# A change to a kernel

A Trainium2 kernel in raw Bass. Each change is traced through the code before it is run; then its result is given, and at the end why.

## The inputs

From the reference program:

~~~python
kernel_name = 'mk_recurrent_d2_jaxref_r8_7eb036'
~~~

The reference program's inputs, by name, type and shape:

~~~text
L0_attn_x: float32 [32, 256, 128]
L0_attn_Wq: float32 [128, 128]
L0_attn_Wk: float32 [128, 128]
L0_attn_Wv: float32 [128, 128]
L0_attn_Wo: float32 [128, 128]
L0_ffn_centroids: float32 [8, 128]
L0_ffn_ln_g: float32 [8, 128]
L0_ffn_ln_b: float32 [8, 128]
L0_ffn_W1: float32 [8, 128, 512]
L0_ffn_b1: float32 [8, 512]
L0_ffn_W2: float32 [8, 512, 128]
L0_ffn_b2: float32 [8, 128]
L1_attn_w_r: float32 [128, 128]
L1_attn_w_k: float32 [128, 128]
L1_attn_w_v: float32 [128, 128]
L1_attn_w_g: float32 [128, 128]
L1_attn_w_o: float32 [128, 128]
L1_attn_time_maa_k: float32 [128]
L1_attn_time_maa_v: float32 [128]
L1_attn_time_maa_r: float32 [128]
L1_attn_time_maa_g: float32 [128]
L1_attn_time_decay: float32 [16]
L1_attn_time_faaaa: float32 [16]
L1_attn_ln_g: float32 [128]
L1_attn_ln_b: float32 [128]
L1_ffn_gate_w: float32 [128, 8]
L1_ffn_gate_b: float32 [8]
L1_ffn_w1: float32 [8, 128, 512]
L1_ffn_b1: float32 [8, 512]
L1_ffn_w2: float32 [8, 512, 128]
L1_ffn_b2: float32 [8, 128]
~~~

## The kernel

This version passes the check below. Parts that the changes do not touch are left out, as marked.

~~~python
from collections import namedtuple
from contextlib import ExitStack
import concourse.bass as bass
from concourse import mybir
ALU = mybir.AluOpType
ACT = mybir.ActivationFunctionType
F32 = mybir.dt.float32
I32 = mybir.dt.int32
U32 = mybir.dt.uint32
AX = mybir.AxisListType
P = 128
B, L, D = 32, 256, 128
TOK = B * L
NT = TOK // P
GT = 4
G = NT // GT
GW = GT * P
E, F = 8, 512
FC = F // P
HEADS, HN = 16, 8
SLOT = 256
HALVES = SLOT // P
CHOICES = (1, 2)
TILES = tuple(TOK * c // SLOT + E - 1 for c in CHOICES)
# ... lines 25 to 38 left out
ENGINES = 5
# ... lines 40 to 44 left out
CREDIT = 2
# ... lines 46 to 58 left out
C_MAA = C_CENT + E
C_GNG = C_MAA + 4
C_GNB = C_GNG + 1
# ... lines 62 to 72 left out
def program(nc, a, out):
    with ExitStack() as ctx:
# ... lines 75 to 81 left out
        S = sb("S", [P, NT, D])
# ... lines 83 to 85 left out
        COLS = sb("COLS", [P, P])
        IDENT = sb("IDENT", [P, P])
# ... lines 88 to 91 left out
        EPSC = sb("EPSC", [P, 3])
# ... lines 93 to 102 left out
        WA = sb("WA", [P, 4, D])
        WT = sb("WT", [P, 5, D])
# ... lines 105 to 114 left out
        WTS = sb("WTS", [P, 3, NT])
# ... lines 116 to 132 left out
        PS = ctx.enter_context(nc.psum_tensor("PS", [P, 8, 512], F32))
# ... lines 134 to 138 left out
        phase_done = sem("phase_done")
# ... lines 140 to 154 left out
        tiles_made = sem("tiles_made")
# ... lines 156 to 183 left out
        RW = some("a1", "xs_in0 xs_in1 turned xt_made mix_steps mixed kv_proj r_proj g_made k_kept v_kept r_kept "
                        "g_kept kv_made kv_added chunk_steps prod_made red_made gn_steps sq_made "
                        "sd_in sd_made yn_made yt_made ya_made yg_made s_made s_kept pad_zeroed")
        def rounds(eng, first, count, body, ways=2, turns=1):
# ... lines 188 to 191 left out
        def tile_rounds(eng, first, end, body):
            start = first
            while start < WB or (end - start) % WB:
                body(start, start % WB, start // WB)
                start += 1
            rounds(eng, start, end - start, body, WB)
        def hold(eng, s, value):
            eng.wait_ge(s, value)
            eng.sem_inc(passed, 1)
        def arrive(sp):
            sp.sem_inc(phase_done, 1)
        def barrier(eng, n):
            eng.drain().then_inc(phase_done, 1)
            eng.wait_ge(phase_done, ENGINES * n)
        def row(arr, g, j):
            return arr[:, bass.ds(g * GT + j, 1), :].rearrange("p a d -> p (a d)")
        def grp(arr, g):
            return arr[:, bass.ds(g * GT, GT), :]
# ... lines 210 to 228 left out
        N_SM = t3(12, NT)
        MEAN, VAR, SD, RS, NB = 0, 5, 7, 9, 11
# ... lines 231 to 247 left out
        F_D = [t4(HALVES, ROW) for _ in range(WB)]
# ... lines 249 to 252 left out
        F_PAR = [t4(FC + 2) for _ in range(2)]
# ... lines 254 to 260 left out
        M_SM = [t7(9, PT) for _ in range(4)]
# ... lines 262 to 271 left out
        R_G = [t6(GW) for _ in range(2)]
        R_P = [t6(1024), B2[:].rearrange("p e d -> p (e d)")]
        R_Y = [t6(GW) for _ in range(2)]
        R_SQ = t6(GW)
        R_YN = t6(GT, D)
        R_XX = R_YN.rearrange("p a b -> p (a b)")
        R_YG = WA[:].rearrange("p a d -> p (a d)")
        R_SM = t6(4, 64)
# ... lines 280 to 295 left out
        def sp_recurrence(sp):
            def load(i, par, use):
                hold(sp, RW.turned, i + 1)
                sp.dma_start(R_XS[par], grp(XN, i)).then_inc((RW.xs_in0, RW.xs_in1)[par], 16)
# ... lines 300 to 306 left out
        def sp_experts(sp, la):
            f = FF[la]
            def load(t, q, use):
# ... lines 310 to 316 left out
                sp.wait_ge(f.h_made, t + CREDIT - WB + 1)
                load_hidden(sp, la, e, q)
                sp.wait_ge(f.y_made, t + CREDIT - WB + 1)
# ... lines 320 to 330 left out
        def all_stored(sp, la):
            f = FF[la]
            sp.wait_ge(f.y_out0, 16 * HALVES * ((TILES[la] + 1) // 2))
            sp.wait_ge(f.y_out1, 16 * HALVES * (TILES[la] // 2))
        def sp_fetch_y(sp):
            def fetch(g):
                q = g % YB
                if g >= YB:
                    sp.wait_ge(CB[1].u_made, g - YB + CREDIT + 1)
# ... lines 340 to 386 left out
        def pe_norm(pe):
            s = LNS
            def turn(i):
                pe.wait_ge(s.xn_made, i + 1)
                if i >= 2:
                    pe.wait_ge(s.xt_made, i - 1)
                for j in range(PT):
                    last = pe.transpose(PS[:, 2 * (i % 2) + j // GT, j % GT * P:(j % GT + 1) * P],
                                        XN[:, i * PT + j, :], IDENT[:])
                last.then_inc(s.xn_turned, 1)
# ... lines 397 to 415 left out
        def pe_linear_attention(pe):
            def turn(g):
                pe.wait_ge(N0.xn_made, g + 1)
                if g >= LEAD:
                    pe.wait_ge(N0.lg_kept, g)
                for j in range(GT):
                    last = pe.transpose(PS[:, TURN_BANKS[g], j * P:(j + 1) * P], XN[:, g * GT + j, :], IDENT[:])
                last.then_inc(AT.turned, 1)
# ... lines 424 to 473 left out
            def turn_back(g):
                pe.wait_ge(AT.out_made, g + 1)
                pe.wait_ge(AT.s_kept, g)
                for j in range(GT):
                    last = pe.transpose(PS[:, 7, j * P:(j + 1) * P], A_O[:, j, :], IDENT[:])
                last.then_inc(AT.o_turned, 1)
            def final(g):
                pe.wait_ge(AT.ot_kept, g + 1)
                for j in range(GT):
                    last = pe.matmul(PS[:, 7, j * D:(j + 1) * D], A_OT[:, j * P:(j + 1) * P], WA[:, 3, :],
                                     start=True, stop=True)
                last.then_inc(AT.s_made, 1)
            def body(g):
# ... lines 487 to 492 left out
                if g > 0:
                    turn_back(g - 1)
                if g + LEAD < G:
                    turn(g + LEAD)
# ... lines 497 to 499 left out
                if g > 0:
                    final(g - 1)
                if g + LEAD < G:
                    logits(g + LEAD)
            turn(0)
            pe.wait_ge(cols_kept, 1)
            logits(0)
            turn(1)
            turn(2)
# ... lines 509 to 511 left out
            logits(2)
            turn(3)
            logits(3)
            for g in range(G):
# ... lines 516 to 522 stand in the diff
            pe.sem_inc(f.y_made, CREDIT)
            loads = LOADS_BEFORE[la]
            def turn(t, q, use):
                par = q % 2
                if la == 0:
                    pe.wait_ge(E0.scaled, t + 1)
                else:
                    pe.wait_ge(rows_in[q], 16 * (loads[q] + use + 1))
                pe.wait_ge(f.xf_made, t + 1)
                rows = F_D[q][:, :, 0:D] if la else F_Z[par]
                for h in range(HALVES):
                    last = pe.transpose(PS[:, par, h * P:(h + 1) * P], rows[:, h, :], IDENT[:])
                last.then_inc(f.turned, 1)
            def hidden(t, q, use):
                par = q % 2
                pe.wait_ge(w_in[q], 32 * (loads[q] + use + 1))
                pe.wait_ge(f.xf_made, t + CREDIT + 1)
                pe.wait_ge(f.hid_made, t + 1)
                for c in range(FC):
                    last = pe.matmul(PS[:, 2 + 2 * par + c // 2, (c % 2) * SLOT:(c % 2 + 1) * SLOT],
                                     F_W1[q][:, c * P:(c + 1) * P], F_X[par], start=True, stop=True)
                last.then_inc(f.h_made, 1)
            def result(t, q, use):
                par = q % 2
                pe.wait_ge(f.hid_made, t + CREDIT + 1)
                pe.wait_ge(f.y_kept if la else E0.summed, t + 1)
                for h in range(HALVES):
                    for c in range(FC):
                        last = pe.matmul(PS[:, 6 + par, h * D:(h + 1) * D], F_H[par][:, c, h * P:(h + 1) * P],
                                         F_W2[q][:, c, :], start=(c == 0), stop=(c == FC - 1))
                last.then_inc(f.y_made, 1)
            def body(t, q, use):
# ... lines 555 to 564 stand in the diff
        def pe_recurrence(pe):
            xs_in = (RW.xs_in0, RW.xs_in1)
            pe.sem_inc(RW.turned, CREDIT)
            def turn(g, par, use):
                pe.wait_ge(xs_in[par], 16 * (use + 1))
                pe.wait_ge(RW.xt_made, g)
                if not (isinstance(g, int) and g < 2):
                    pe.wait_ge(RW.g_kept, g - 1)
                for j in range(GT):
                    last = pe.transpose(PS[:, 0, j * P:(j + 1) * P], R_XS[par][:, j, :], IDENT[:])
                last.then_inc(RW.turned, 1)
            def project_kvr(g, first=False):
# ... lines 577 to 579 left out
                if not first:
                    pe.wait_ge(RW.yg_made, g - 2)
                    pe.wait_ge(RW.yn_made, g - 2)
                    pe.wait_ge(RW.s_kept, g - 3 + CREDIT)
                for i in range(3):
                    for j in range(GT):
                        last = pe.matmul(PS[:, 1 + i, j * D:(j + 1) * D], R_MIX[:, i, j * P:(j + 1) * P],
                                         WT[:, i, :], start=True, stop=True)
# ... lines 588 to 590 left out
            def project_g(g):
                pe.wait_ge(RW.xt_made, g + 2 if not isinstance(g, int) or g + 2 <= G else G)
                pe.matmul(PS[:, 0, :], WT[:, 3, :], R_MIX[:, 3, :], start=True, stop=True).then_inc(RW.g_made, 1)
            def chunk(g, par, c):
# ... lines 595 to 599 left out
                for h in range(4):
                    kv = KV[par].rearrange("p (h t q) -> p h t q", t=GT, q=64)[:, 4 * c + h, :, :]
                    ps = PS[:, 4 + 2 * (c % 2) + h // 2, (h % 2) * 256:(h % 2 + 1) * 256]
                    pv = ps.rearrange("p (t q) -> p t q", q=64)
                    pe.matmul(pv, TOEP[:, 4 * c + h, 0:P], kv, start=True, stop=False)
# ... lines 605 to 610 stand in the diff
                pe.wait_ge(RW.k_kept, g + 3 if not isinstance(g, int) or g + 3 <= G else G)
                pe.wait_ge(RW.kv_added, g + 3 if not isinstance(g, int) or g + 3 <= G else G)
                for j in range(GT):
                    last = pe.transpose(PS[:, 1, j * P:(j + 1) * P], R_YN[:, j, :], IDENT[:])
                last.then_inc(RW.yt_made, 1)
            def final(g):
                pe.wait_ge(RW.yg_made, g + 1)
                pe.wait_ge(RW.v_kept, g + 4 if not isinstance(g, int) or g + 4 <= G else G)
                for j in range(GT):
                    last = pe.matmul(PS[:, 2, j * D:(j + 1) * D], R_YG[:, j * P:(j + 1) * P], WT[:, 4, :],
                                     start=True, stop=True)
                last.then_inc(RW.s_made, 1)
            def body(g, par, use, has=(1, 1, 1, 1)):
# ... lines 624 to 630 left out
                if has[0]:
                    final(g - 2)
                if has[3]:
                    turn(g + 2, par, use + 1)
# ... lines 635 to 637 left out
                if has[1]:
                    turn_back(g - 1)
            turn(0, 0, 0)
            turn(1, 1, 0)
            pe_ranks(pe)
            project_kvr(0, True)
# ... lines 644 to 651 stand in the diff
            rounds(eng, 2, G - 4, body, turns=2)
            body(G - 2, (G - 2) % 2, (G - 2) // 2, (1, 1, 1, 0))
            body(G - 1, (G - 1) % 2, (G - 1) // 2, (1, 1, 0, 0))
        def act_merge(act):
            s = LNS
            def root(i):
                act.wait_ge(s.var_made, i + 1)
                nc.scalar.activation(M_SM[i % 4][:, 6, :], M_SM[i % 4][:, 5, :], ACT.Sqrt).then_inc(s.sd_made, 1)
            def apply(i):
                act.wait_ge(s.rs_made, i + 1)
                for j in range(PT):
                    last = nc.scalar.activation(XN[:, i * PT + j, :], X[:, i * PT + j, :], ACT.Identity,
                                                scale=M_SM[i % 4][:, 7, j:j + 1], bias=M_SM[i % 4][:, 8, j:j + 1])
                last.then_inc(s.xn_made, 1)
            def keep(i):
# ... lines 667 to 669 left out
                nc.scalar.activation(M_T[i % 2].rearrange("p (b a) c -> p b (a c)", b=2),
                                     PS[:, 2 * (i % 2):2 * (i % 2) + 2, :], ACT.Copy).then_inc(s.xt_made, 1)
# ... lines 672 to 680 left out
        def act_linear_attention(act):
            def root(b):
                tiles = slice(BATCHES[b][0] * GT, BATCHES[b][1] * GT)
                act.wait_ge(N0.var_made, b + 1)
                nc.scalar.activation(N_SM[:, SD:SD + 2, tiles], N_SM[:, VAR:VAR + 2, tiles], ACT.Sqrt
                                     ).then_inc(N0.sd_made, 1)
            def normalize(g):
                act.wait_ge(N0.rs_made, batch_of(g) + 1)
                for j in range(g * GT, (g + 1) * GT):
                    last = nc.scalar.activation(XN[:, j, :], X[:, j, :], ACT.Identity, scale=N_SM[:, RS, j:j + 1],
                                                bias=N_SM[:, NB, j:j + 1])
                last.then_inc(N0.xn_made, 1)
# ... lines 693 to 708 left out
            def exps(g, par):
# ... lines 710 to 712 left out
                nc.scalar.activation(A_VA[par][:, :, 0:D], kv[:, :, 1, :], ACT.Copy).then_inc(AT.v_made, 1)
                nc.scalar.activation(A_E2.rearrange("p a b -> p (a b)"), PS[:, 1, :], ACT.Exp
                                     ).then_inc(AT.eq_made, 1)
            def keep_out(g):
                act.wait_ge(AT.o_turned, g + 1)
                nc.scalar.activation(A_OT, PS[:, 7, :], ACT.Copy).then_inc(AT.ot_kept, 1)
            def keep_s(g):
                act.wait_ge(AT.s_made, g + 1)
                nc.scalar.activation(S[:, g * GT:(g + 1) * GT, :], PS[:, 7, :].rearrange("p (a d) -> p a d", d=D), ACT.Copy
                                     ).then_inc(AT.s_kept, 1)
            def decays(heads):
                act.wait_ge(lw_made, 2)
                act.wait_ge(expo_made, 1)
                for h in heads:
                    nc.scalar.activation(TOEP[:, h, :], EXPO, ACT.Exp, scale=LW[:, h:h + 1]).then_inc(exp_made, 1)
            def body(g):
# ... lines 729 to 736 left out
                if g + LEAD + 1 < G:
                    normalize(g + LEAD + 1)
# ... lines 739 to 747 left out
            nc.scalar.activation(COLS[:], PS[:, 7, 0:P], ACT.Copy).then_inc(cols_kept, 1)
            normalize(0)
            root(1)
            keep_turned(0)
            normalize(1)
            normalize(2)
# ... lines 754 to 758 left out
            normalize(3)
# ... lines 760 to 762 left out
            normalize(4)
            keep_logits(3)
            for g in range(G):
# ... lines 766 to 772 stand in the diff
                act.wait_ge(rows_in[q], 16 * (use + 1))
                act.wait_ge(f.turned, t + 1)
                for h in range(HALVES):
                    last = nc.scalar.activation(F_Z[q % 2][:, h, :], F_D[q][:, h, 0:D], ACT.Identity,
                                                scale=F_D[q][:, h, D + 1:D + 2])
                last.then_inc(E0.scaled, 1)
            def hidden(t, q):
                par = q % 2
                act.wait_ge(f.h_made, t + CREDIT + 1)
                act.wait_ge(f.par_made, t + 1)
                act.wait_ge(f.y_made, t + 1)
                for c in range(FC):
                    last = nc.scalar.activation(
                        F_H[par][:, c, :], PS[:, 2 + 2 * par + c // 2, (c % 2) * SLOT:(c % 2 + 1) * SLOT],
                        func, bias=F_PAR[par][:, c:c + 1])
                last.then_inc(f.hid_made, 1)
            def silu(t, q):
                act.wait_ge(E0.summed, t + CREDIT + 1)
                nc.scalar.activation(F_Y[q % 2], F_Y[q % 2], ACT.Silu).then_inc(f.y_kept, 1)
            def both(t, q, use):
                scale(t + 2, (q + 2) % WB, use + (q + 2) // WB)
# ... lines 794 to 800 stand in the diff
                scale(t, t, 0)
            hidden(0, 0)
            tile_rounds(act, 1, n - 2, both)
            for t in (n - 2, n - 1):
                hidden(t, t % WB)
                silu(t - 1, (t - 1) % WB)
            silu(n - 1, (n - 1) % WB)
        def act_combine(act):
            b = CB[1]
            def first_choice(g, q, use):
                act.wait_ge(got[q], GOT_BEFORE + 16 * CHOICES[1] * (use + 1))
                act.wait_ge(b.u_made, g + CREDIT - 1)
                for j in range(GT):
                    last = nc.scalar.activation(PS[:, q % 2, j * D:(j + 1) * D], C_Y[q][:, j, :], ACT.Identity,
                                                scale=WTS[:, 0, bass.ds(g * GT + j, 1)])
                last.then_inc(w0_made, 1)
            def silu(g, par):
                act.wait_ge(b.u_made, g + CREDIT + 1)
                act.wait_ge(b.post_steps, g + CREDIT - 1)
                nc.scalar.activation(PS[:, C_SILU + par, :], PS[:, C_TOTAL + par, :], ACT.Silu).then_inc(b.silu_made, 1)
            def body(g, q, use):
                first_choice(g, q, use)
# ... lines 823 to 825 left out
            act.wait_ge(b.u_made, CREDIT)
# ... lines 827 to 832 left out
        def act_recurrence(act):
            def keep_turned(g, par):
                act.wait_ge(RW.turned, g + CREDIT + 1)
                nc.scalar.activation(R_XT[par][:, :, 1:L + 1], PS[:, 0, :].rearrange("p (s t) -> p s t", s=2),
                                     ACT.Copy).then_inc(RW.xt_made, 1)
            def keep_kvr(g, par):
# ... lines 839 to 841 left out
                for ps, dst, s in ((1, R_K, RW.k_kept), (2, R_V, RW.v_kept), (3, R_R[par], RW.r_kept)):
                    if ps == 3:
                        act.wait_ge(RW.r_proj, g + 1)
                    nc.scalar.activation(dst.rearrange("p (h t n) -> p t h n", t=GT, n=HN),
                                         PS[:, ps, :].rearrange("p (t h n) -> p t h n", t=GT, n=HN),
                                         ACT.Copy).then_inc(s, 1)
            def gates(g, par, first=False):
                act.wait_ge(RW.g_made, g + 1)
                if not first:
                    act.wait_ge(RW.yg_made, g - 1)
                nc.scalar.activation(R_G[par], PS[:, 0, :], ACT.Silu).then_inc(RW.g_kept, 1)
            def squares(g, par):
                act.wait_ge(RW.red_made, 4 * g + 4)
                nc.scalar.activation(R_SQ, R_Y[par], ACT.Square).then_inc(RW.sq_made, 1)
            def roots(g):
                act.wait_ge(RW.sd_in, g + 1)
                nc.scalar.activation(R_SM[:, 2, :], R_SM[:, 1, :], ACT.Sqrt, scale=1.0 / HN,
                                     bias=EPSC[:, 2:3]).then_inc(RW.sd_made, 1)
            def affine(g):
# ... lines 861 to 866 stand in the diff
                                     ).then_inc(RW.s_kept, 1)
            def body(g, par, use, has=(1, 1, 1, 1)):
                if has[1]:
# ... lines 870 to 874 left out
                if has[0]:
                    keep_s(g - 2)
                if has[3]:
                    keep_turned(g + 2, par)
                if has[1]:
                    affine(g - 1)
                if has[2]:
                    gates(g + 1, 1 - par, not has[1])
            act.sem_inc(RW.s_kept, CREDIT)
            keep_turned(0, 0)
            keep_turned(1, 1)
            keep_kvr(0, 0)
            gates(0, 0, True)
            all_groups(act, body)
# ... lines 889 to 896 stand in the diff
                v.tensor_tensor(sm[:, 0, :], st[:, :, 1], st[:, :, 4], ALU.add).then_inc(s.ln_steps, k.one())
                v.tensor_tensor(sm[:, 1, :], st[:, :, 1], st[:, :, 4], ALU.subtract)
                v.tensor_tensor(sm[:, 2, :], st[:, :, 2], st[:, :, 5], ALU.add).then_inc(s.ln_steps, k.one())
            def squares():
                v.wait_ge(s.ln_steps, k.all())
                v.scalar_tensor_tensor(out=sm[:, 3, :], in0=sm[:, 1, :], scalar=D / 4.0, in1=sm[:, 1, :],
                                       op0=ALU.mult, op1=ALU.mult).then_inc(s.ln_steps, k.one())
                v.tensor_scalar(sm[:, 0, :], sm[:, 0, :], 0.5, None, ALU.mult).then_inc(s.ln_steps, k.one())
# ... lines 905 to 907 left out
            def variance():
                v.wait_ge(s.ln_steps, k.all())
                v.tensor_scalar(sm[:, 5, :], sm[:, 4, :], 1.0 / D, LN_EPS, ALU.mult, ALU.add
                                ).then_inc(s.var_made, 1)
            return sums, squares, both, variance
        def dve_norm(v):
# ... lines 914 to 920 left out
            def variances(b):
# ... lines 922 to 932 left out
                v.tensor_scalar(sm[MEAN], sm[0], 0.5, None, ALU.mult).then_inc(s.ln_steps, k.one())
# ... lines 934 to 937 left out
                v.tensor_scalar(sm[VAR], sm[4], 1.0 / D, LN_EPS, ALU.mult, ALU.add).then_inc(s.rt_steps, kr.one())
# ... lines 939 to 941 left out
            def scales(b):
                tiles = slice(BATCHES[b][0] * GT, BATCHES[b][1] * GT)
                sm = [N_SM[:, i, tiles] for i in range(12)]
                v.wait_ge(s.sd_made, b + 1)
                v.reciprocal(N_SM[:, RS:RS + 2, tiles], N_SM[:, SD:SD + 2, tiles]).then_inc(s.rt_steps, kr.one())
# ... lines 947 to 977 left out
            def slots(p):
# ... lines 979 to 987 left out
                v.tensor_tensor(D_EQ[:, tiles, :], ranks, D_OH[:, p, PT:2 * PT, :], ALU.mult).then_inc(s.ranks_read, 1)
# ... lines 989 to 1011 left out
        def dve_merge(v, choose):
            b, s = CB[0], LNS
            k = Steps(s.ln_steps, 6)
            def gate(i):
                v.wait_ge(got[i % YB], 16 * (i // YB + 1))
                v.tensor_tensor(M_Y[i], M_Y[i], pair(S, i), ALU.mult).then_inc(b.post_steps, 1)
# ... lines 1018 to 1028 left out
            def inverses(i):
                v.wait_ge(s.sd_made, i + 1)
                v.reciprocal(M_SM[i % 4][:, 7, :], M_SM[i % 4][:, 6, :]).then_inc(b.u_steps, 1)
            def shifts(i):
                sm = M_SM[i % 4]
                v.wait_ge(b.u_steps, i + 1)
                v.scalar_tensor_tensor(out=sm[:, 8, :], in0=sm[:, 0, :], scalar=-1.0, in1=sm[:, 7, :],
                                       op0=ALU.mult, op1=ALU.mult).then_inc(s.rs_made, 1)
            def logits(i):
                v.wait_ge(s.logits_made, i + 1)
                v.tensor_tensor(pair(LG, i), PS[:, 4 + i % 2, 0:PT * E].rearrange("p (t e) -> p t e", e=E),
                                GB[:].unsqueeze(1).to_broadcast([P, PT, E]), ALU.add).then_inc(s.lg_kept, 1)
# ... lines 1041 to 1057 left out
        def dve_route(v):
# ... lines 1059 to 1078 left out
            def chosen():
# ... lines 1080 to 1113 left out
            def tiles():
# ... lines 1115 to 1118 left out
                v.tensor_copy(TE[:], TEF[:]).then_inc(tiles_made, 1)
            names = "choose chosen weights running_totals begins slots tiles"
            return namedtuple("Route", names)(choose, chosen, weights, running_totals, begins, slots, tiles)
        def dve_linear_attention(v):
# ... lines 1123 to 1143 left out
            def divide(g):
# ... lines 1145 to 1148 left out
                v.reciprocal(A_DD, A_DD).then_inc(AT.out_steps, ko.one())
# ... lines 1150 to 1154 left out
            def body(g):
# ... lines 1156 to 1183 left out
                if 8 <= g < 12:
                    for h in range(4 * (g - 8), 4 * (g - 7)):
                        v.wait_ge(toep_cut, h + 1)
                        v.scalar_tensor_tensor(out=TOEP[:, h, 0:P], in0=IDENT[:], scalar=TU[:, h:h + 1],
                                               in1=TOEP[:, h, 0:P], op0=ALU.mult, op1=ALU.add)
# ... lines 1189 to 1205 left out
            for g in range(G):
                body(g)
            wv = WT[:, 1, :].rearrange("p (h m) -> p h m", m=HN)
            v.wait_ge(N0.lg_kept, WEIGHT_AT + 2)
            v.tensor_reduce(WVM[:], wv, AX.X, ALU.add).then_inc(wv_meaned, 1)
# ... lines 1211 to 1217 stand in the diff
            v.sem_inc(f.y_kept, CREDIT)
            if la == 0:
                v.sem_inc(E0.summed, CREDIT)
            def destinations(t, q, use):
                kd.at(t)
                v.wait_ge(rows_in[q], 16 * (LOADS_BEFORE[la][q] + use + 1))
                if not (isinstance(t, int) and t < WB):
                    v.wait_ge((f.y_out0, f.y_out1)[q % 2], 16 * HALVES * (2 * use + q // 2 - 1))
# ... lines 1226 to 1230 left out
                v.tensor_tensor(c, first, TEF[:, bass.ds(t, 1)].to_broadcast([P, HALVES]), ALU.not_equal
                                ).then_inc(f.dst_steps, kd.one())
                v.wait_ge(f.dst_steps, kd.all())
                v.scalar_tensor_tensor(out=c, in0=c, scalar=float(TOK), in1=number, op0=ALU.mult, op1=ALU.add
# ... lines 1235 to 1237 left out
            def inputs(t, q, use):
                par = q % 2
                e = v.value_load(TE[0:1, bass.ds(t, 1)], min_val=0, max_val=E - 1)
                hold(v, f.hid_made, t + 1)
                if la == 0:
                    v.tensor_copy(F_PAR[par][:, FC:FC + 1], COLS[:, bass.ds(e + C_LNG, 1)])
                    v.tensor_copy(F_PAR[par][:, FC + 1:FC + 2], COLS[:, bass.ds(e + C_LNB, 1)])
                v.tensor_copy(F_PAR[par][:, 0:FC], COLS[:, bass.ds(e * FC + C_B1[la], FC)]
                              ).then_inc(f.par_made, 1)
                destinations(t, q, use)
                v.wait_ge(f.turned, t + CREDIT + 1)
                v.wait_ge(f.h_made, t + 1)
                v.wait_ge(f.par_made, t + 1)
                ps = PS[:, par, 0:SLOT]
                if la == 0:
                    v.tensor_scalar(F_X[par], ps, F_PAR[par][:, FC:FC + 1], F_PAR[par][:, FC + 1:FC + 2],
                                    ALU.mult, ALU.add).then_inc(f.xf_made, 1)
                else:
                    v.tensor_copy(F_X[par], ps).then_inc(f.xf_made, 1)
                return e
            def out_bias(e, t, q):
                par = q % 2
                if isinstance(t, int) and t == 0:
                    v.wait_ge(b2_in, 16 * (la + 1))
                b2 = B2[:, bass.ds(e, 1), :]
                if la == 0:
                    hold(v, E0.summed, t + 1)
                    v.tensor_tensor(F_U[par], F_D[q][:, :, 0:D], b2.to_broadcast([P, HALVES, D]), ALU.add
                                    ).then_inc(f.b2_made, 1)
                    return
                hold(v, f.y_kept, t + 1)
                v.tensor_copy(F_B2[par], b2.rearrange("p e d -> p (e d)")).then_inc(f.b2_made, 1)
            def result(t, q, use):
                par = q % 2
                v.wait_ge(f.y_made, t + CREDIT + 1)
                v.wait_ge(f.b2_made, t + 1)
                v.wait_ge(f.dst_steps, kd.per * (t + 1))
                if not (isinstance(t, int) and t < 2):
                    v.wait_ge((f.y_out0, f.y_out1)[par], 16 * HALVES * (2 * use + q // 2))
                ps = PS[:, 6 + par, 0:SLOT].rearrange("p (h d) -> p h d", d=D)
                if la == 0:
                    v.tensor_tensor(F_Y[par], ps, F_U[par], ALU.add).then_inc(E0.summed, 1)
                    return
                v.tensor_tensor(F_Y[par], ps, F_B2[par].unsqueeze(1).to_broadcast([P, HALVES, D]), ALU.add
                                ).then_inc(f.y_kept, 1)
            def body(t, q, use):
# ... lines 1284 to 1290 stand in the diff
            for t in (n - 2, n - 1):
                result(t, t % WB, t // WB)
        def dve_combine(v):
            b = CB[1]
            v.sem_inc(b.u_made, CREDIT)
            v.sem_inc(b.post_steps, CREDIT)
            def total(g, q):
                par = q % 2
                v.wait_ge(w0_made, g + 1)
                v.wait_ge(b.silu_made, g - 1 if not isinstance(g, int) else max(g - 1, 0))
                for j in range(GT):
                    y = slice(j * D, (j + 1) * D)
                    last = v.scalar_tensor_tensor(out=PS[:, C_TOTAL + par, y], in0=C_Y[q][:, GT + j, :],
                                                  scalar=WTS[:, 1, bass.ds(g * GT + j, 1)], in1=PS[:, par, y],
                                                  op0=ALU.mult, op1=ALU.add)
                last.then_inc(b.u_made, 1)
            def gated(g, par):
                v.wait_ge(b.silu_made, g + 1)
                if not (isinstance(g, int) and g < 2):
                    v.wait_ge(b.x_made, g - 1)
                v.tensor_tensor(C_G[par], PS[:, C_SILU + par, :].rearrange("p (a d) -> p a d", d=D), grp(S, g), ALU.mult
                                ).then_inc(b.post_steps, 1)
            def body(g, q, use):
# ... lines 1314 to 1321 left out
        def pool_combine(pool):
            b = CB[1]
            for g in range(G):
                tiles = slice(g * GT, (g + 1) * GT)
                pool.wait_ge(b.post_steps, g + CREDIT + 1)
                pool.tensor_tensor(X[:, tiles, :], C_G[g % 2], X[:, tiles, :], ALU.add).then_inc(b.x_made, 1)
        def dve_recurrence(v, route):
# ... lines 1329 to 1333 left out
            v.sem_inc(RW.prod_made, CREDIT)
# ... lines 1335 to 1348 left out
            def products(g, par, c):
# ... lines 1350 to 1352 left out
                if not (isinstance(g, int) and 4 * g + c < 2):
                    v.wait_ge(RW.red_made, 4 * g + c - 1)
# ... lines 1355 to 1359 left out
            def total(g, par, c):
                v.wait_ge(RW.prod_made, 4 * g + c + 1 + CREDIT)
                v.tensor_reduce(R_Y[par][:, c * P:(c + 1) * P].rearrange("p (a m) -> p a m", m=HN),
                                R_P[c % 2].rearrange("p (a m n) -> p a m n", n=HN, m=HN), AX.X, ALU.add
                                ).then_inc(RW.red_made, 1)
            def sum_squares(g):
                v.wait_ge(RW.sq_made, g + 1)
                v.tensor_reduce(R_SM[:, 1, :], R_SQ.rearrange("p (a m) -> p a m", m=HN), AX.X, ALU.add
                                ).then_inc(RW.sd_in, 1)
            def last_products(g, par):
                v.wait_ge(RW.k_kept, g + 1)
                v.wait_ge(RW.v_kept, g + 1)
                if not (isinstance(g, int) and g < 2):
                    v.wait_ge(RW.chunk_steps, 4 * g - 4)
                for h in range(12, HEADS):
                    kv = KV[par].rearrange("p (h t m n) -> p h t m n", t=GT, m=HN, n=HN)[:, h, :, :, :]
                    k = PS[:, 1, :].rearrange("p (t h n) -> p t h n", t=GT, n=HN)[:, :, h, :]
                    vals = R_V.rearrange("p (h t m) -> p h t m", t=GT, m=HN)[:, h, :, :]
                    last = v.tensor_tensor(kv, k.unsqueeze(2).to_broadcast([P, GT, HN, HN]),
                                           vals.unsqueeze(3).to_broadcast([P, GT, HN, HN]), ALU.mult)
                last.then_inc(RW.kv_added, 1)
            def inverses(g):
                kc.at(g)
                v.wait_ge(RW.sd_made, g + 1)
                v.wait_ge(RW.r_kept, g + 3 if not isinstance(g, int) or g + 3 <= G else G)
                v.reciprocal(PS[:, 3, 0:64], R_SM[:, 2, :]).then_inc(RW.gn_steps, kc.one())
            def normalize(g, par):
                v.wait_ge(RW.gn_steps, kc.all())
                v.tensor_tensor(R_YN.rearrange("p t (h m) -> p h t m", m=HN),
# ... lines 1389 to 1394 stand in the diff
                v.wait_ge(RW.s_made, g)
                v.tensor_tensor(R_YG, PS[:, 1, :], R_G[par], ALU.mult).then_inc(RW.yg_made, 1)
            def body(g, par, use, has=(1, 1, 1, 1)):
# ... lines 1398 to 1409 left out
                if before:
                    inverses(g - 1)
                total(g, par, 2)
                if before:
                    normalize(g - 1, other)
                products(g, par, 3)
                total(g, par, 3)
                if before:
                    gate(g - 1, other)
# ... lines 1419 to 1421 left out
            route.chosen()
# ... lines 1423 to 1426 left out
            route.begins()
            last_products(0, 0)
            route.slots()
# ... lines 1430 to 1438 stand in the diff
            row = lambda n: a[n].rearrange("(o d) -> o d", o=1)
            sp.dma_start(TD[:], row("L1_attn_time_decay").to_broadcast([P, HEADS])).then_inc(td_in, 16)
            def load_x(g):
# ... lines 1442 to 1451 left out
            for c, n in ((C_MAA, "time_maa_k"), (C_MAA + 1, "time_maa_v"), (C_MAA + 2, "time_maa_r"),
                         (C_MAA + 3, "time_maa_g"), (C_GNG, "ln_g"), (C_GNB, "ln_b")):
# ... lines 1454 to 1461 left out
            sp.dma_start(GB[:], row("L1_ffn_gate_b").to_broadcast([P, E])).then_inc(params_in, 16)
            sp.dma_start(TU[:], row("L1_attn_time_faaaa").to_broadcast([P, HEADS])).then_inc(params_in, 16)
# ... lines 1464 to 1481 left out
            arrive(sp)
# ... lines 1483 to 1487 left out
            sp.wait_ge(phase_done, ENGINES)
# ... lines 1489 to 1493 left out
            all_stored(sp, 0)
            sp_fetch_pairs(sp)
            barrier(sp, 2)
# ... lines 1497 to 1503 stand in the diff
                sp.wait_ge(s, G // 2 * 16 * GT * CHOICES[1])
            for t in range(WB):
# ... lines 1506 to 1512 stand in the diff
            sp_fetch_y(sp)
        @block.gpsimd
        def _(pool):
# ... lines 1516 to 1521 left out
            made(pool.affine_select(out=IDENT[:], in_=ONES[:], compare_op=ALU.is_equal, fill=0.0, base=0,
# ... lines 1523 to 1525 left out
            bv = BLOCK[:, 0:D].rearrange("p (h n) -> p h n", n=HN)
            ov = ONES[:].rearrange("p (h n) -> p h n", n=HN)
            made(pool.affine_select(out=bv, in_=ov, compare_op=ALU.is_ge, fill=0.0, base=0,
                                    pattern=[[-HN, HEADS], [0, HN]], channel_multiplier=1))
            made(pool.affine_select(out=bv, in_=bv, compare_op=ALU.is_ge, fill=0.0, base=HN - 1,
                                    pattern=[[HN, HEADS], [0, HN]], channel_multiplier=-1))
            made(pool.affine_select(out=BLOCK[:, D:D + HEADS], in_=ONES[:, 0:HEADS], compare_op=ALU.is_ge, fill=0.0,
                                    base=0, pattern=[[-HN, HEADS]], channel_multiplier=1))
            made(pool.affine_select(out=BLOCK[:, D:D + HEADS], in_=BLOCK[:, D:D + HEADS], compare_op=ALU.is_ge,
                                    fill=0.0, base=HN - 1, pattern=[[HN, HEADS]], channel_multiplier=-1))
# ... lines 1536 to 1555 left out
            barrier(pool, 1)
            pool_store_y(pool, 0)
            barrier(pool, 2)
            def kv_products(g, par):
# ... lines 1560 to 1562 left out
                for c in range(3):
                    of_heads = slice(c * HEADS, (c + 1) * HEADS)
                    k = R_K.rearrange("p (a n) -> p a n", n=HN)[:, of_heads, :]
                    vals = R_V.rearrange("p (a m) -> p a m", m=HN)[:, of_heads, :]
                    pool.tensor_tensor(
                        KV[par].rearrange("p (a m n) -> p a m n", n=HN, m=HN)[:, of_heads, :, :],
                        k.unsqueeze(2).to_broadcast([P, HEADS, HN, HN]),
                        vals.unsqueeze(3).to_broadcast([P, HEADS, HN, HN]), ALU.mult).then_inc(RW.kv_made, 1)
# ... lines 1571 to 1579 left out
            for g in range(G):
                if g + 1 < G:
                    kv_products(g + 1, (g + 1) % 2)
                if g == 0:
                    pool.wait_ge(slots_made, 1)
# ... lines 1585 to 1591 stand in the diff
        def _(pe):
            pe.wait_ge(consts_made, 1)
            pe.wait_ge(cols_in, COL_PARAMS)
            pe.transpose(PS[:, 7, 0:P], ROWS, IDENT[:]).then_inc(cols_turned, 1)
            pe_linear_attention(pe)
            barrier(pe, 1)
            pe_experts(pe, 0)
# ... lines 1599 to 1606 stand in the diff
            nc.scalar.activation(LW[:], TD[:], ACT.Exp).then_inc(lw_made, 1)
            act_linear_attention(act)
            barrier(act, 1)
            act_experts(act, 0, ACT.Relu)
# ... lines 1611 to 1618 stand in the diff
            v.memset(ROWS, 0.0).then_inc(rows_zeroed, 1)
            v.memset(EMPTY, 0.0).then_inc(rows_zeroed, 1)
            v.memset(D_OH, 0.0)
            v.memset(D_RUN[:, 0, :], 0.0)
            for par in range(2):
                v.memset(A_VA[par][:, :, D:D + HEADS], 1.0)
            v.wait_ge(lw_made, 1)
            v.tensor_scalar(LW[:], LW[:], 1.0e4, -1.0, ALU.min, ALU.mult).then_inc(lw_made, 1)
            dve_linear_attention(v)
            barrier(v, 1)
            dve_experts(v, 0)
            route = dve_route(v)
# ... lines 1631 to 1638 stand in the diff
        'L0_ffn_ln_b', 'L0_ffn_W1', 'L0_ffn_b1', 'L0_ffn_W2', 'L0_ffn_b2', 'L1_attn_w_r', 'L1_attn_w_k',
        'L1_attn_w_v', 'L1_attn_w_g', 'L1_attn_w_o', 'L1_attn_time_maa_k', 'L1_attn_time_maa_v',
        'L1_attn_time_maa_r', 'L1_attn_time_maa_g', 'L1_attn_time_decay', 'L1_attn_time_faaaa', 'L1_attn_ln_g',
        'L1_attn_ln_b', 'L1_ffn_gate_w', 'L1_ffn_gate_b', 'L1_ffn_w1', 'L1_ffn_b1', 'L1_ffn_w2', 'L1_ffn_b2']
def kernel(**inputs):
# ... lines 1644 to 1649 left out
    for name in _INS:
        arr = _np.ascontiguousarray(inputs[name])
# ... lines 1652 to 1657 left out
~~~

## The check

Each version is built for the chip and then run in the instruction-level simulator with its race detector on. The run must end, and the outputs must be finite and agree with the reference within bounds. A version can fail by a data race, a semaphore race, a deadlock, NaN or inf, wrong values, a read of memory that it has not written, or a refusal by the build. The simulator fills memory that was never written with NaN and refuses most reads of bytes that still belong to an earlier tile. The race detector takes semaphore waits and drains, with what follows from them, as order. Queue order serves between TensorE's matmuls and transposes, except in the row-tile case below; on another engine it does not order a compute instruction's write after an earlier compute instruction's read, whatever the distance. It also counts as data races, when nothing orders them, two engines on one PSUM bank and 32-partition quadrant, reads included; two matmuls from different row tiles of one tiling mode into one bank and quadrant; and two Pool instructions in which different Q7 cores both read or both write the same 16 partitions, the cores being counted from each operand's start partition. A wait on an engine's compute instruction covers its earlier compute instructions. Most reads of SBUF or PSUM bytes last written under another tensor's name are refused, padding included.

## Change 1, to the kernel above

~~~diff
--- before.py
+++ after.py
@@ -516,7 +516,7 @@
                 body(g)
             turn_back(G - 1)
             final(G - 1)
-        def pe_experts(pe, la):
+        def pe_experts(pe, la, last_turn=None, last_final=None):
             f, n = FF[la], TILES[la]
             pe.sem_inc(f.turned, CREDIT)
             pe.sem_inc(f.h_made, CREDIT)
@@ -555,10 +555,18 @@
                 turn(t + 1, (q + 1) % WB, use + (q + 1) // WB)
                 hidden(t, q, use)
                 result(t - 1, (q - 1) % WB, use + (q - 1) // WB)
+            if la:
+                pe.wait_ge(RW.g_kept, G)
             turn(0, 0, 0)
             turn(1, 1, 0)
             hidden(0, 0, 0)
-            tile_rounds(pe, 1, n - 1, body)
+            if la:
+                last_turn()
+                turn(2, 2, 0)
+                hidden(1, 1, 0)
+                last_final()
+                result(0, 0, 0)
+            tile_rounds(pe, 1 + la, n - 1, body)
             hidden(n - 1, (n - 1) % WB, (n - 1) // WB)
             for t in (n - 2, n - 1):
                 result(t, t % WB, t // WB)
@@ -605,6 +613,17 @@
                     last = pe.matmul(pv[:, 1::2, :], TOEP[:, 4 * c + h, P:2 * P], kv[:, 0::2, :],
                                      start=False, stop=True)
                 last.then_inc(RW.chunk_steps, 1)
+            def last_turn():
+                pe.wait_ge(RW.yn_made, G)
+                for j in range(GT):
+                    last = pe.transpose(PS[:, 7, j * P:(j + 1) * P], R_YN[:, j, :], IDENT[:])
+                last.then_inc(RW.yt_made, 1)
+            def last_final():
+                pe.wait_ge(RW.yg_made, G)
+                for j in range(GT):
+                    last = pe.matmul(PS[:, 7, j * D:(j + 1) * D], R_YG[:, j * P:(j + 1) * P], WT[:, 4, :],
+                                     start=True, stop=True)
+                last.then_inc(RW.s_made, 1)
             def turn_back(g):
                 pe.wait_ge(RW.yn_made, g + 1)
                 pe.wait_ge(RW.yg_made, g)
@@ -644,8 +663,7 @@
             project_g(0)
             all_groups(pe, body)
             final(G - 2)
-            turn_back(G - 1)
-            final(G - 1)
+            pe_experts(pe, 1, last_turn, last_final)
         def all_groups(eng, body):
             body(0, 0, 0, (0, 0, 1, 1))
             body(1, 1, 0, (0, 1, 1, 1))
@@ -766,7 +784,7 @@
                 body(g)
             keep_out(G - 1)
             keep_s(G - 1)
-        def act_experts(act, la, func):
+        def act_experts(act, la, func, last_affine=None, last_keep=None):
             f = FF[la]
             act.sem_inc(f.hid_made, CREDIT)
             def scale(t, q, use):
@@ -794,7 +812,11 @@
                 hidden(t, q)
                 silu(t - 1, (q - 1) % WB)
             if la:
-                tile_rounds(act, 0, TILES[la], lambda t, q, use: hidden(t, q))
+                hidden(0, 0)
+                last_affine()
+                hidden(1, 1)
+                last_keep()
+                tile_rounds(act, 2, TILES[la], lambda t, q, use: hidden(t, q))
                 return
             n = TILES[0]
             for t in range(3):
@@ -861,6 +883,14 @@
                 act.wait_ge(RW.yt_made, g + 1)
                 nc.scalar.activation(PS[:, 1, :], PS[:, 1, :], ACT.Identity, scale=COLS[:, C_GNG:C_GNG + 1],
                                      bias=COLS[:, C_GNB:C_GNB + 1]).then_inc(RW.ya_made, 1)
+            def last_affine():
+                act.wait_ge(RW.yt_made, G)
+                nc.scalar.activation(PS[:, 7, :], PS[:, 7, :], ACT.Identity, scale=COLS[:, C_GNG:C_GNG + 1],
+                                     bias=COLS[:, C_GNB:C_GNB + 1]).then_inc(RW.ya_made, 1)
+            def last_keep():
+                act.wait_ge(RW.s_made, G)
+                nc.scalar.activation(grp(S, G - 1), PS[:, 7, :].rearrange("p (a d) -> p a d", d=D), ACT.Copy
+                                     ).then_inc(RW.s_kept, 1)
             def keep_s(g):
                 hold(act, RW.s_made, g + 1)
                 nc.scalar.activation(grp(S, g), PS[:, 2, :].rearrange("p (a d) -> p a d", d=D), ACT.Copy
@@ -889,8 +919,7 @@
             squares(G - 1, (G - 1) % 2)
             keep_s(G - 2)
             roots(G - 1)
-            affine(G - 1)
-            keep_s(G - 1)
+            act_experts(act, 1, ACT.Gelu, last_affine, last_keep)
         def variance_stages(v, s, k, st, sm):
             def sums():
                 v.wait_ge(s.ln_steps, k.all())
@@ -1211,7 +1240,7 @@
             v.wait_ge(wv_meaned, 1)
             v.scalar_tensor_tensor(out=wv, in0=WVM[:].unsqueeze(2).to_broadcast([P, HEADS, HN]), scalar=-1.0 / HN,
                                    in1=wv, op0=ALU.mult, op1=ALU.add)
-        def dve_experts(v, la):
+        def dve_experts(v, la, last_normalize=None, last_gate=None):
             f, n = FF[la], TILES[la]
             kd = Steps(f.dst_steps, 3 if la else 1)
             v.sem_inc(f.xf_made, CREDIT)
@@ -1284,7 +1313,14 @@
                 e = inputs(t + 1, (q + 1) % WB, use + (q + 1) // WB)
                 result(t - 1, (q - 1) % WB, use + (q - 1) // WB)
                 out_bias(e, t + 1, (q + 1) % WB)
-            chosen = [inputs(t, t, 0) for t in range(2)]
+            if la:
+                hold(v, tiles_made, 1)
+                chosen = [inputs(0, 0, 0)]
+                last_normalize()
+                chosen.append(inputs(1, 1, 0))
+                last_gate()
+            else:
+                chosen = [inputs(t, t, 0) for t in range(2)]
             for t in range(2):
                 out_bias(chosen[t], t, t)
             tile_rounds(v, 1, n - 1, body)
@@ -1389,6 +1425,19 @@
                                 R_Y[par].rearrange("p (h t m) -> p h t m", t=GT, m=HN),
                                 PS[:, 3, 0:64].rearrange("p (h t) -> p h t", t=GT).unsqueeze(3)
                                 .to_broadcast([P, HEADS, GT, HN]), ALU.mult).then_inc(RW.yn_made, 1)
+            def last_normalize():
+                inv = R_SM[:, 3, :]
+                v.wait_ge(RW.sd_made, G)
+                v.reciprocal(inv, R_SM[:, 2, :]).then_inc(RW.gn_steps, 1)
+                v.wait_ge(RW.gn_steps, G)
+                v.tensor_tensor(R_YN.rearrange("p t (h m) -> p h t m", m=HN),
+                                R_Y[(G - 1) % 2].rearrange("p (h t m) -> p h t m", t=GT, m=HN),
+                                inv.rearrange("p (h t) -> p h t", t=GT).unsqueeze(3)
+                                .to_broadcast([P, HEADS, GT, HN]), ALU.mult).then_inc(RW.yn_made, 1)
+            def last_gate():
+                v.wait_ge(RW.ya_made, G)
+                v.wait_ge(RW.s_made, G - 1)
+                v.tensor_tensor(R_YG, PS[:, 7, :], R_G[(G - 1) % 2], ALU.mult).then_inc(RW.yg_made, 1)
             def gate(g, par):
                 v.wait_ge(RW.ya_made, g + 1)
                 v.wait_ge(RW.g_kept, g + 1)
@@ -1430,9 +1479,7 @@
             all_groups(v, body)
             route.tiles()
             sum_squares(G - 1)
-            inverses(G - 1)
-            normalize(G - 1, (G - 1) % 2)
-            gate(G - 1, (G - 1) % 2)
+            dve_experts(v, 1, last_normalize, last_gate)
         block = ctx.enter_context(nc.Block())
         @block.sync
         def _(sp):
@@ -1497,7 +1544,6 @@
             sp_recurrence(sp)
             sp.wait_ge(RW.chunk_steps, 4 * (G - 1))
             sp.wait_ge(tiles_made, 1)
-            arrive(sp)
             for t in range(2):
                 first_weights(sp, 1, t)
             for s in (SC.sent0, SC.sent1):
@@ -1506,7 +1552,7 @@
                 load_rows(sp, 1, t, t)
             for t in range(2, WB):
                 first_weights(sp, 1, t)
-            sp.wait_ge(phase_done, 3 * ENGINES)
+            sp.wait_ge(RW.red_made, 4 * G)
             load_b2(sp, 1)
             sp_experts(sp, 1)
             all_stored(sp, 1)
@@ -1585,7 +1631,6 @@
                 send(g)
             for par in range(2):
                 pool.wait_ge(rows_sent[par], G // 2 * 16 * GT * CHOICES[1])
-            barrier(pool, 3)
             pool_store_y(pool, 1)
             pool_combine(pool)
         @block.tensor
@@ -1599,8 +1644,6 @@
             pe_norm(pe)
             barrier(pe, 2)
             pe_recurrence(pe)
-            barrier(pe, 3)
-            pe_experts(pe, 1)
         @block.scalar
         def _(act):
             act.wait_ge(td_in, 16)
@@ -1611,8 +1654,6 @@
             act_merge(act)
             barrier(act, 2)
             act_recurrence(act)
-            barrier(act, 3)
-            act_experts(act, 1, ACT.Gelu)
             act_combine(act)
         @block.vector
         def _(v):
@@ -1631,8 +1672,6 @@
             dve_merge(v, route.choose)
             barrier(v, 2)
             dve_recurrence(v, route)
-            barrier(v, 3)
-            dve_experts(v, 1)
             route.weights()
             dve_combine(v)
 _INS = ['L0_attn_x', 'L0_attn_Wq', 'L0_attn_Wk', 'L0_attn_Wv', 'L0_attn_Wo', 'L0_ffn_centroids', 'L0_ffn_ln_g',
~~~

### Trace

1. Hunks in order.
- `pe_experts` gains `last_turn`/`last_final`, a wait on `RW.g_kept`, a new prologue and a loop starting at tile 2.
- PE `last_turn`/`last_final` use bank 7. The PE recurrence tail now calls the experts.
- `act_experts` interleaves `last_affine`/`last_keep`, both on bank 7. The ACT tail changes likewise.
- `dve_experts` interleaves `last_normalize`/`last_gate`, with the inverse moved from bank 3 to `R_SM[:, 3, :]`.
- SP drops its arrival at barrier 3 and waits on `RW.red_made` before `load_b2`.
- `barrier(…, 3)` goes on Pool, PE, ACT and DVE.

2. Barrier arithmetic. All four `barrier(…, 3)` calls, the SP `arrive` and `phase_done, 3 * ENGINES` go together. No printed wait for the third round remains, so the removal alone leaves no stuck wait. What is lost is the drain of ACT and DVE before expert writes, so each expert bank needs its own order.

3. Can the prologue deadlock?
- PE `turn(0)` needs `g_kept` G, from `gates(G-1)`, and `xf_made` 1, which is credit.
- DVE `inputs(0)` needs `hid_made` 1, the ACT credit after `roots(G-1)`. That root needs `sd_in` G, from `sum_squares(G-1)`, which stands before `dve_experts`.
- `inputs(0)` then needs `turned` 3 (two credits plus turn(0)) and gives `xf_made` 3. PE `hidden(0)` gives `h_made` 3 and ACT `hidden(0)` gives `hid_made` 3.
- DVE `last_normalize` gives `yn_made` G, and PE `last_turn` gives `yt_made` G.
- `inputs(1)` needs `turned` 4, already issued by turn(1).
- ACT `last_affine`, DVE `last_gate` and PE `last_final` follow one another through `ya_made` and `yg_made`.
- ACT `last_keep` waits for `s_made` G, and nothing PE needs before `last_final` stands behind it on ACT.

The printed waits contain no cycle.

4. Banks 0 and 1 at `turn(0)` and `turn(1)`.
- Bank 0's last recurrence reader is `gates(G-1)`, and `pe.wait_ge(RW.g_kept, G)` covers it.
- Bank 1 held `turn_back(G-2)`, the ACT affine and DVE `gate(G-2)`. PE `final(G-2)` waited for `yg_made` G-1, and `turn_back(G-2)` waited for `k_kept` and `kv_added` at G.

Both banks are free.

5. Banks 2 and 3 at `hidden(0)`.
- For bank 3, `inverses(G-2)` waits for `r_kept` G, and `turn_back(G-2)` waits for `yn_made` G-1. Ordered.
- Bank 2 was written by `final(G-2)` and is read by ACT `keep_s(G-2)`. Does PE wait for that read? `hidden(0)` waits for `w_in`, for `xf_made` 3 and for `hid_made` 1.
- Here `hid_made` 1 is met by `act.sem_inc(f.hid_made, CREDIT)`, which stands after `keep_s(G-2)` and `roots(G-1)`.
- The Trainium skill's PSUM page says an increment by a sequencer-only instruction is no completion signal for the engine work before it. The DVE path reaches `hid_made` through the same credit, and DVE waits for `sd_made` only after `inputs(0)`.

If the detector treats this credit as sequencer-only, this is a race. If it treats the credit as covering earlier ACT work, it is ordered. That leaves it possible rather than certain.

6. Banks 4 to 6. PE `hidden(1)` (4, 5) and `result(0)` (6) follow `last_turn`, which waited for `yn_made` G. That DVE instruction stands after every `products` read of banks 4 to 7, and a wait on it covers them. No conflict.

7. Bank 7 along the tail. `last_turn` writes it and ACT `last_affine` rewrites it after `yt_made` G. DVE `last_gate` reads it after `ya_made` G, and PE `last_final` overwrites it after `yg_made` G. ACT `last_keep` reads it after `s_made` G. Every link up to that read is closed; the open question is who next writes bank 7.

8. The next writer is `result(1)`, since `PS[:, 6 + par, …]` with par 1 is bank 7. PE order after `last_final` is `result(0)`, then body(2): `turn(3)`, `hidden(2)`, `result(1)`.
- `result(1)` waits for `f.hid_made` ≥ 1 + 2 + 1 = 4. ACT's count is 2 from credit, 3 after hidden(0) and 4 after hidden(1).
- The ACT order is `hidden(0)`, `last_affine()`, `hidden(1)`, `last_keep()`, tile 2. Count 4 is therefore reached before `last_keep`.
- Its other wait, `f.y_kept` ≥ 2, is met by the two credits from `v.sem_inc(f.y_kept, CREDIT)`.

9. Does another wait on the path cover `last_keep`?
- PE `hidden(2)` waits for `hid_made` 3 and `xf_made` 5.
- `xf_made` 5 comes from DVE `inputs(2)`, which holds on `hid_made` 3 and waits for `turned` 5, `h_made` 3 and `par_made` 3. None is an ACT instruction after `last_keep`.
- `turn(3)` waits for rows and for `xf_made` 4, from `inputs(1)`.
- `RW.s_kept` is waited for in the printed code only by `project_kvr` and the attention's own counterpart; no line in `pe_experts` names it, and its body is printed in full.
- The first ACT increment after `last_keep` that PE sees is `hid_made` 5, at `result(2)` or `hidden(4)`.
- Some SP and DVE lines are left out, but the printed ones hold no wait on `s_kept`.

So PE's write of bank 7 and ACT's read of bank 7 have no order between them. They touch the same bank and all four quadrants, and even the same columns 0 to 255. Queue order on ACT does not help, because the order needed is between two engines.

10. Could timing hide it? `last_keep` is one 512-column activation started after `last_final`, while `result(1)` comes after eight result matmuls, two transposes and four hidden matmuls. The real overlap may be rare and the values right, but between two engines the detector counts only waits and drains, with what follows from them, so distance gives no order.

11. Remaining places.
- `R_SM[:, 3, :]` lies inside `t6(4, 64)`, and `last_normalize` writes it before reading it. The reciprocal's increment and the `gn_steps` G wait order the pair if `kc` counts one per group, as the single `kc.one()` suggests.
- `load_b2` overwrites B2, which is `R_P[1]`. Its last reader is `total(G-1, 3)`, covered by `red_made` 4G.
- `R_G[(G-1) % 2]` in `last_gate` is complete: ACT's `ya_made` G comes after `gates(G-1)`.
- Overlaps of `F_X`, `F_H` and `F_PAR` with the `t6` buffers depend on layout lines left out, and are not judged.

12. Weighing. The deadlock question closed and the operands are legal. Step 8 is missing an order on every schedule: `last_keep`'s read of bank 7 against `result(1)`'s write. Step 5 is a second, less certain one on bank 2, which would be met earlier and has the same kind. The forecast is a data race reported on PSUM.

Verdict before the run: it fails with a data race (chance of passing: 10 in 100).

### Result

The version failed with a data race.

~~~text
PsumBankConflict: PSUM bank conflict (core 0): PE WRITE(PS) and the earlier Activation READ(PS) both use PSUM bank 2, partitions 0-31, and nothing orders them: the earlier instruction is Activation instruction #705 and engine PE is only synchronized with Activation instructions through #704.
Prior Instruction I-5271 : ACT Activation out=[dt.float32@S_set+7168:[[8192, 128], [1, 512]]] in=[dt.float32@PS_set+1024:[[4096, 128], [1, 512]], 0, 1, 0] func=ActivationFunctionType.Copy  update:S[s_kept_a1]++1
Current Instruction I-4145 :  PE Matmult wait:S[hid_made_1]>=1 out=[dt.float32@PS_set+1024:[[4096, 128], [1, 256]]] in=[dt.float32@ARENA_set+1044:[[11012, 128], [1, 256]], dt.float32@XN2_set:[[8192, 128], [1, 128]]] start_tensor_calc=True stop_tensor_calc=True tile_size=(128, 128) tile_position=(0, 0) 
~~~

## Trying a fix

Step 5 found this fault: Activation #705 is `keep_s(G - 2)` reading bank 2, PE I-4145 is `hidden(0)`, and `hid_made_1` >= 1 is only the credit. PE needs `RW.s_kept` there. Step 8's bank 7 gap needs the final `RW.s_kept` count before `result(1)`.

~~~diff
--- before.py
+++ after.py
@@ -558,4 +558,5 @@
             if la:
                 pe.wait_ge(RW.g_kept, G)
+                pe.wait_ge(RW.s_kept, G - 1 + CREDIT)
             turn(0, 0, 0)
             turn(1, 1, 0)
@@ -567,4 +568,5 @@
                 last_final()
                 result(0, 0, 0)
+                pe.wait_ge(RW.s_kept, G + CREDIT)
             tile_rounds(pe, 1 + la, n - 1, body)
             hidden(n - 1, (n - 1) % WB, (n - 1) // WB)
~~~

`RW.s_kept` reaches `G - 1 + CREDIT` with `keep_s(G - 2)` and `G + CREDIT` with `last_keep`, so both reads precede the PE writes. Neither wait deadlocks: the first needs `final(G - 2)`, the second `last_final` and `hidden(1)`, all issued earlier on PE. The increment left uncounted by the first wait follows it through `s_made`. The remaining risk is an arena overlap in left-out lines that the removed barrier used to protect. Chance of passing: 77 in 100.

The patched version passed the check.

The run confirms that both waits together pass the check; it was not run on a chip. The patch cures the fault and keeps the interleaving, but orders slightly more than needed: the first wait also holds `turn(0)` and `turn(1)`, which do not write bank 2, and the second also holds `turn(3)` and `hidden(2)`, which do not write bank 7. No run tested the bank 7 wait alone, so its need rests on the code.

## Why change 1 failed

The rule is from the Trainium skill's PSUM page: a sequencer-only increment does not signal completion of earlier engine work. A bank's reader therefore has to be waited for through its own increment, through that of a later engine instruction on the same engine, or through a drain. Before the change `barrier(act, 3)`, which drains ACT before its increment, protected both keeps.

The missing order is real on a chip too. By the PSUM page an overlap raises `PSUM_COLLISION` and can spoil the read; how often they would overlap was not run.

The trace in hindsight. The forecast of a PSUM data race was right, but its leading cause was not the reported one. Step 8 decided it, on bank 7; step 5 held the reported pair and left it open.

Step 5, "possible rather than certain": false. The credit does not cover `keep_s(G - 2)`, with no drain or wait for that read before it, by the page that step cites.

Step 12, "a second, less certain one on bank 2": false for the same reason. That pair is equally unordered and is met first.

The bank 7 fault of steps 8 and 9 recounts correctly. The failing run stopped before it, and the patched version closes it by waiting for `G + CREDIT`, 18 with G = 16, ahead of `result(1)`.

Step 11 rested on left-out layout lines and on a guess about `kc`.

To carry over. When a barrier with drains is removed between two phases, list each engine's last access to each PSUM bank in the old phase, read or write, and find a wait that covers it before the new phase's first write by another engine: on its own increment, on that of a later engine instruction of its engine, or on a drain's, directly or through another engine that waited for it. A credit posted by `sem_inc` on the reader's engine, with no drain or wait for the reader before it, does not count.
